# A change to a kernel

A Trainium2 kernel in raw Bass. Each change is traced through the code before it is run; then its result is given, and at the end why.

## The inputs

From the reference program:

~~~python
kernel_name = 'mk_flamingo_gated_d2_seqx_r4_f7f0a2'
~~~

The reference program's inputs, by name, type and shape:

~~~text
x: float32 [8, 256, 256]
ctx_1024: float32 [8, 120, 256]
mask_Bx1x1xS2_ff0: float32 [8, 1, 1, 120]
g_xattn: float32 [2]
g_ffn: float32 [2]
L0_xattn_Wq: float32 [256, 256]
L0_xattn_bq: float32 [256]
L0_xattn_Wk: float32 [256, 256]
L0_xattn_bk: float32 [256]
L0_xattn_Wv: float32 [256, 256]
L0_xattn_bv: float32 [256]
L0_xattn_Wo: float32 [256, 256]
L0_xattn_bo: float32 [256]
L0_ffn_router_w: float32 [256, 8]
L0_ffn_w_gate: float32 [8, 256, 688]
L0_ffn_w_up: float32 [8, 256, 688]
L0_ffn_w_down: float32 [8, 688, 256]
L1_xattn_Wq: float32 [256, 256]
L1_xattn_bq: float32 [256]
L1_xattn_Wk: float32 [256, 256]
L1_xattn_bk: float32 [256]
L1_xattn_Wv: float32 [256, 256]
L1_xattn_bv: float32 [256]
L1_xattn_Wo: float32 [256, 256]
L1_xattn_bo: float32 [256]
L1_ffn_router_w: float32 [8, 256]
L1_ffn_w1_all: float32 [8, 256, 256]
L1_ffn_w2_all: float32 [8, 256, 256]
~~~

## The kernel

This version passes the check below. Parts that the changes do not touch are left out, as marked.

~~~python
from contextlib import ExitStack
import concourse.bass as bass
from concourse import mybir
F32 = mybir.dt.float32
BF16 = mybir.dt.bfloat16
I32 = mybir.dt.int32
U32 = mybir.dt.uint32
ALU = mybir.AluOpType
ACT = mybir.ActivationFunctionType
X = mybir.AxisListType.X
P = 128
NEG = -1000000000.0
def need(eng, sem, value):
    if not isinstance(value, int) or value > 0:
        eng.wait_ge(sem, value)
def apart(eng, passed, *waits):
    for sem, v in waits:
        need(eng, sem, v)
    if any(not isinstance(v, int) for _, v in waits):
        eng.sem_inc(passed, 1)
def flamingo_kernel(nc, x, ctx_rows, mask, g_xattn, g_ffn, attn_w, attn_b, router_w, experts, out):
    NB, S, D = x.shape
    K = ctx_rows.shape[1]
    H = 16
    DH = D // H
    HP = P // DH
    KT = D // P
    NT = NB * S // P
    QT = S // P
    NE = router_w[0].shape[1]
    TOPK = 2
    CH = 4 * K
    HID = [experts[0][0].shape[2], experts[1][0].shape[2]]
    KD = [-(-h // P) for h in HID]
    MAX_BLOCKS = (NT * P * TOPK + NE * (P - 1)) // P
    REGION = NT * P + P
    UPW = [2 * HID[0], HID[1]]
    EW = [KT * UPW[l] + KD[l] * D for l in range(2)]
    U3 = 3
    assert MAX_BLOCKS % U3 == 0 and QT == 2 and KT == 2
    xs_dram = nc.dram_tensor("xs_dram", [NE * REGION, D], F32, kind="Internal").ap()
    ys_dram = nc.dram_tensor("ys_dram", [MAX_BLOCKS * P, D], F32, kind="Internal").ap()
    es = ExitStack()
    with es:
        def sb(name, shape, dt=F32):
            return es.enter_context(nc.sbuf_tensor(name, shape, dt))
        def sem(name):
            return es.enter_context(nc.semaphore(name))
# ... lines 49 to 55 left out
        bv = sb("bv", [P, 2, D])
        bo = sb("bo", [P, 2, D])
        gates = sb("gates", [P, 4])
        tg = sb("tg", [P, 4])
        mask3 = sb("mask3", [P, NB, K], BF16)
        ctx_sb = sb("ctx_sb", [P, D])
        ctxT = sb("ctxT", [P, KT, K])
        kT = sb("kT", [P, KT, K])
        v_tmp = sb("v_tmp", [P, D])
        v_pad = sb("v_pad", [P, H, 4 * DH])
        xn1 = sb("xn1", [P, QT, D])
        xn1T = sb("xn1T", [P, KT, S])
        qT = sb("qT", [P, KT, S])
        pT = sb("pT", [P, 2, 4 * P])
        rsums = sb("rsums", [P, KT, 2, P])
        cT = sb("cT", [P, KT, P])
        xn2 = sb("xn2", [P, QT, D])
        share = sb("share", [P, 3968])
        s_sb = share[:, 0:2 * HP * K].rearrange("p (h n) -> p h n", h=2)
        kbd = share[:, 2 * HP * K:4 * HP * K].rearrange("p (m h k) -> p m h k", m=2, h=HP)
        xg = share[:, 0:768].rearrange("p (u d) -> p u d", u=U3)
        xgT = share[:, 768:1024].rearrange("p (k n) -> p k n", k=KT)
        act_sb = share[:, 1024:1712]
        h_sb = share[:, 1712:2400]
# ... lines 80 to 82 left out
        p_buf = w_all[:, (NE - 1) * EW[0]:(NE - 1) * EW[0] + 2 * H * K].rearrange("p (q n) -> p q n", q=2)
# ... lines 84 to 126 left out
        ident = sb("ident", [P, P])
# ... lines 128 to 137 left out
        ps = es.enter_context(nc.psum_tensor("ps", [P, 8, 512], F32))
# ... lines 139 to 147 left out
        D_ga = sem("results_gathered")
        D_out = [sem(f"out_stored{i}") for i in range(2)]
        C_g = sem("consts_pool")
        C_v = sem("consts_vector")
        C_a = sem("gates_ready")
        p_k, p_xnT, p_q, p_v, p_ctx = (sem(n) for n in ("k_psum", "xn1T_psum", "q_psum", "v_psum", "ctxT_psum"))
        p_s, p_t, p_pv, p_o = (sem(n) for n in ("scores_psum", "probsT_psum", "ctx_chunk_psum", "o_psum"))
        p_x2, p_lg, p_rk = (sem(n) for n in ("xn2T_psum", "logits_psum", "rank_psum"))
        a_k, a_xnT, a_q, a_ctx = (sem(n) for n in ("k_sb_ready", "xn1T_ready", "q_ready", "ctxT_ready"))
        a_t, a_exp, a_x2, a_lg = (sem(n) for n in ("probsT_ready", "exp_ready", "xn2T_ready", "logits_ready"))
        d_v, d_max, d_sub, d_c = (sem(n) for n in ("v_ready", "max_ready", "shifted_ready", "cT_ready"))
        d_o, d_res, d_st2, d_mv2, d_xn2 = (sem(n) for n in ("o_read", "residual_ready", "stats2_ready", "meanvar2_ready", "xn2_ready"))
        d_st1, d_mv1, d_xn1 = (sem(n) for n in ("stats1_ready", "meanvar1_ready", "xn1_ready"))
        d_r1, d_mask, d_rk, d_slot, d_cum = (sem(n) for n in ("route_step", "mask_ready", "rank_read", "slots_ready", "cum_ready"))
        d_r2 = sem("route2_step")
        d_keep = sem("batch_kept")
        d_f = sem("final_route_step")
        d_rs = sem("inverse_sums_ready")
        d_m = sem("mask_split_step")
        d_tm = sem("top_max_ready")
        d_comb, d_c1, d_yn = (sem(n) for n in ("combined", "combine_step", "gather_index_ready"))
        g_kbd, g_ve2, g_rs2, g_ve1, g_rs1, g_vp = (sem(n) for n in (
            "kbd_ready", "vareps2", "rstd2_ready", "vareps1", "rstd1_ready", "vpad_ready"))
        f_cnt = sem("count_psum")
        f_exp = sem("top_exp_ready")
        b_x, b_up, b_h, b_hT, b_y = (sem(n) for n in ("blkT_psum", "up_psum", "h_used", "hT_psum", "y_psum"))
        e_x, e_act, e_hT, e_hTv, e_y, e_h = (sem(n) for n in ("blkT_ready", "act_ready", "hT_ready_a", "hT_ready_v", "y_ready", "h_ready"))
# ... lines 175 to 177 left out
        NSMALL = 2 * 5 + 3
        def run_steps(eng, l, step):
            step(-1, False, True, True, False)
            step(0, True, True, True, False)
            step(1, True, True, True, True)
            with eng.Fori(2, NB - 2) as b:
                step(b, True, True, True, True)
            step(NB - 2, True, True, False, True)
            step(NB - 1, True, False, False, True)
            step(NB, False, False, False, True)
        def run_blocks(eng, l, step):
            for j in range(U3 + 1):
                step(j, j % U3, (j - 1) // U3, j == 0, False)
            with eng.Fori(1, (MAX_BLOCKS - U3) // U3) as i:
                for u in range(U3):
                    step(U3 * i + (1 + u), (1 + u) % U3, i, False, False)
            for j in (MAX_BLOCKS - 2, MAX_BLOCKS - 1):
                step(j, j % U3, (j - 1) // U3, False, j == MAX_BLOCKS - 1)
        UP = [[(0, 0, 344), (1, HID[0], 344), (2, 344, 344), (3, HID[0] + 344, 344)], [(0, 0, HID[1])]]
        DOWN = [[(c, min(P, HID[l] - c * P)) for c in range(KD[l])] for l in range(2)]
        @block.sync
        def _(sp):
            xv = x.rearrange("b (t p) d -> p (b t) d", p=P)
            def load_ctx(l, b):
                sp.dma_start(ctx_sb[0:K, :], ctx_rows[b % NB if isinstance(b, int) else b, :, :]).then_inc(L_ctx, 16)
            def load_att(l):
                for i in (1, 0, 2, 3):
                    sp.dma_start(w_att[:, i, :, :], attn_w[l][i].rearrange("(k p) n -> p k n", p=P)).then_inc(L_w, 16)
            sp.dma_start(x_sb[:, 0:2, :], xv[:, 0:2, :]).then_inc(L_x[0], 16)
            sp.dma_start(ctx_sb[0:K, :], ctx_rows[0, :, :]).then_inc(L_ctx, 16)
            load_att(0)
            for l in range(2):
                q_b, k_b, v_b, o_b = attn_b[l]
                sp.dma_start(bq[:, l, :], q_b).then_inc(L_small, 16)
                sp.dma_start(bk[:, l, :], k_b).then_inc(L_small, 16)
                sp.dma_start(bv[:, l, :], v_b.unsqueeze(0).to_broadcast([P, D])).then_inc(L_small, 16)
                sp.dma_start(bo[:, l, :], o_b.unsqueeze(0).to_broadcast([P, D])).then_inc(L_small, 16)
                sp.dma_start(wr[:, l, :, :], router_w[l].rearrange("(k p) n -> p k n", p=P)).then_inc(L_small, 16)
            sp.dma_start(mask_bc, mask.unsqueeze(0).to_broadcast([P, NB, K])).then_inc(L_small, 16)
            sp.dma_start(gates[:, 0:2], g_xattn.unsqueeze(0).to_broadcast([P, 2])).then_inc(L_small, 16)
            sp.dma_start(gates[:, 2:4], g_ffn.unsqueeze(0).to_broadcast([P, 2])).then_inc(L_small, 16)
            for i, (a, z) in enumerate(((2, 4), (4, 8), (8, 16))):
                sp.dma_start(x_sb[:, a:z, :], xv[:, a:z, :]).then_inc(L_x[i + 1], 16)
            for l in range(2):
                with sp.Fori(1, NB) as b:
                    sp.wait_ge(p_ctx, NB * l + b)
                    sp.dma_start(ctx_sb[0:K, :], ctx_rows[bass.ds(b, 1), :, :].rearrange("b k d -> (b k) d")).then_inc(L_ctx, 16)
                sp.wait_ge(p_ctx, NB * (l + 1))
                if l == 0:
                    sp.dma_start(ctx_sb[0:K, :], ctx_rows[0, :, :]).then_inc(L_ctx, 16)
                    sp.wait_ge(p_o, NT)
                    load_att(1)
                sp.wait_ge(D_sc, 16 * TOPK * NT * (l + 1))
                sp.wait_ge(D_pad, 16 * NE * (l + 1))
                sp.wait_ge(d_f, 16 + 22 * l)
                def load_block(j, u):
                    J = MAX_BLOCKS * l + j
                    if not (isinstance(j, int) and j < U3):
                        sp.wait_ge(b_x, J - U3 + 1)
                    row = sp.value_load(xrow_i[0:1, bass.ds(j, 1)], min_val=0, max_val=NE * REGION - P)
                    sp.dma_start(xg[:, u, :], xs_dram[bass.ds(row, P), :]).then_inc(L_xg[u], 16)
                def store_block(j, u):
                    J = MAX_BLOCKS * l + j
                    sp.wait_ge(e_y, J + 1)
                    sp.dma_start(ys_dram[bass.ds(j * P, P), :], y_sb[:, u, :]).then_inc(D_y[u], 16)
                for j in range(U3):
                    load_block(j, j)
                with sp.Fori(1, MAX_BLOCKS // U3) as i:
                    for u in range(U3):
                        load_block(U3 * i + u, u)
                        store_block(U3 * i + (u - U3), u)
                for j in range(MAX_BLOCKS - U3, MAX_BLOCKS):
                    store_block(j, j % U3)
            ov = out.rearrange("b (t p) d -> p b t d", p=P)
            for b in range(NB):
                sp.wait_ge(d_comb, NT + 2 * (b + 1))
                sp.dma_start(ov[:, b, :, :], x_sb[:, 2 * b:2 * b + 2, :]).then_inc(D_out[b % 2], 16)
            sp.wait_ge(D_out[0], 16 * NB // 2)
            sp.wait_ge(D_out[1], 16 * NB // 2)
        @block.gpsimd
        def _(g):
            g.memset(ident[:], 0.0).then_inc(C_g, 1)
            g.memset(hmask[:], 1.0).then_inc(C_g, 1)
            g.memset(tri[:], 1.0).then_inc(C_g, 1)
            g.memset(ones[:], 1.0).then_inc(C_g, 1)
            g.memset(lower[:], 1.0).then_inc(C_g, 1)
            g.memset(mhalf[:], -0.5).then_inc(C_g, 1)
            g.wait_ge(C_g, 6)
            g.affine_select(out=ident[:], in_=ident[:], compare_op=ALU.not_equal, fill=1.0, base=0,
                            pattern=[[-1, P]], channel_multiplier=1).then_inc(C_g, 1)
            g.affine_select(out=hmask[:], in_=hmask[:], compare_op=ALU.is_ge, fill=0.0, base=0,
                            pattern=[[-DH, HP]], channel_multiplier=1).then_inc(C_g, 1)
            g.wait_ge(C_g, 8)
            g.affine_select(out=hmask[:], in_=hmask[:], compare_op=ALU.is_ge, fill=0.0, base=DH - 1,
                            pattern=[[DH, HP]], channel_multiplier=-1).then_inc(C_g, 1)
            g.affine_select(out=tri[:], in_=tri[:], compare_op=ALU.is_ge, fill=0.0, base=-1,
                            pattern=[[1, P]], channel_multiplier=-1).then_inc(C_g, 1)
            g.affine_select(out=lower[:], in_=lower[:], compare_op=ALU.is_ge, fill=0.0, base=-1,
                            pattern=[[1, NE], [-1, NE]], channel_multiplier=0).then_inc(C_g, 1)
            def ramp(t, n, step, base, per):
                return g.iota(t, pattern=[[step, n]], base=base, channel_multiplier=per,
                              allow_small_or_imprecise_dtypes=True)
            ramp(iota8[:], NE, 1, 0, 0)
            ramp(eR[:], NE, REGION, 0, 0)
            ramp(padbase[:], NE, REGION, 0, 1)
            ramp(thr[:], NT, P, 0, 0).then_inc(C_g, 1)
            ramp(jrow[:], MAX_BLOCKS, 1, 0, 0).then_inc(C_g, 1)
            g.memset(v_pad[:], 0.0).then_inc(C_g, 1)
            g.wait_ge(C_g, 14)
            for s in range(2):
                g.memset(v_pad[:, s::2, (2 + s) * DH:(3 + s) * DH], 1.0).then_inc(C_g, 1)
            def rstd(mv, ve, out_, ready, s_ve, v_ve, s_out):
                g.tensor_scalar(ve, mv, 1e-5, None, ALU.add).then_inc(s_ve, 1)
                g.wait_ge(s_ve, v_ve)
                g.tensor_tensor(out_, ve, ready, ALU.pow).then_inc(s_out, 1)
            for l in range(2):
                def ln1_rstd(B):
                    apart(g, g_passed, (d_mv1, 2 * B + 2))
                    rstd(mv1[:, :, 1], ve1[:], rstd1[:], mhalf[:], g_ve1, B + 1, g_rs1)
                def gather(B):
                    apart(g, g_passed, (d_yn, B + 1))
                    for t in range(2):
                        for k in range(TOPK):
                            g.indirect_dma_start(yg[:, 0, t, k, :], None, ys_dram,
                                                 bass.IndirectOffsetOnAxis(ap=ynow[:, t, k:k + 1], axis=0)
                                                 ).then_inc(D_ga, 16)
                def ln2_rstd(U, qt):
                    apart(g, g_passed, (d_mv2, U + 1))
                    rstd(mv2[:, qt, 1:2], ve2[:, qt:qt + 1], rstd2[:, qt:qt + 1], mhalf[:, 0:1], g_ve2, U + 1, g_rs2)
# ... lines 307 to 311 left out
                def step(b, cur, nxt, nn, prev):
                    B = NB * l + b
                    if nxt:
                        g.wait_ge(a_k, B + 2)
                        if cur:
                            g.wait_ge(p_s, 4 * B + 4)
                        g.tensor_tensor(kbd, kT[:, :, :].unsqueeze(2).to_broadcast([P, KT, HP, K]),
                                        hmask[:, :].unsqueeze(1).unsqueeze(3).to_broadcast([P, KT, HP, K]),
                                        ALU.mult).then_inc(g_kbd, 1)
                    if cur:
                        ln2_rstd(2 * B, 0)
                    if nn and l == 1:
                        gather(b + 2)
                    if prev:
                        apart(g, g_passed, (d_slot, B))
                        for t in range(2):
                            for k in range(TOPK):
                                g.indirect_dma_start(xs_dram, bass.IndirectOffsetOnAxis(ap=slot_now[:, t, k:k + 1], axis=0),
                                                     xn1[:, t, :], None).then_inc(D_sc, 16)
                    if cur:
                        ln2_rstd(2 * B + 1, 1)
                    if nxt:
                        apart(g, g_passed, (d_v, B + 2), (p_pv, 8 * B + 8 if cur else 0))
                        for s in range(2):
                            i = g.tensor_copy(v_pad[0:K, s::2, s * DH:(s + 1) * DH],
                                              v_tmp[0:K, :].rearrange("p (g s d) -> p s g d", s=2, d=DH)[:, s, :, :])
                        i.then_inc(g_vp, 1)
                    if nn:
                        ln1_rstd(B + 2)
# ... lines 341 to 357 left out
        def _(a):
# ... lines 359 to 379 left out
            for l in range(2):
                def ctx_evac(B):
                    a.wait_ge(p_ctx, B + 1)
                    if not (isinstance(B, int) and B == 0):
                        a.wait_ge(p_v, B)
                    a.copy(ctxT[:, :, :], ps[:, 7, 0:KT * K].rearrange("p (k n) -> p k n", k=KT)).then_inc(a_ctx, 1)
                def t_evac(U, c):
                    a.wait_ge(p_t, 4 * U + c + 1)
                    need(a, p_pv, 4 * U + c - 1)
                    a.copy(pT[0:K, c % 2, :], ps[0:K, 4 + c % 2, :]).then_inc(a_t, 1)
                def exp(U, qt, h):
                    a.wait_ge(d_sub, 2 * U + h + 1)
                    need(a, p_t, 4 * U - 4)
                    a.activation(p_buf[:, qt, h * HP * K:(h + 1) * HP * K], s_sb[:, h, :], ACT.Exp).then_inc(a_exp, 1)
                def x2_evac(U):
                    a.wait_ge(p_x2, U + 1)
                    need(a, p_lg, U)
                    a.copy(xn2T[:, :, :], ps[:, 7, 0:KT * P].rearrange("p (k n) -> p k n", k=KT)).then_inc(a_x2, 1)
                def lg_evac(U, B, qt):
                    a.wait_ge(p_lg, U + 1)
                    need(a, d_mask, B)
                    a.copy(logits[:, qt, :], ps[:, 7, 0:NE]).then_inc(a_lg, 1)
                ctx_evac(NB * l)
                def step(b, cur, nxt, nn, prev):
                    B = NB * l + b
                    U = 2 * B
                    if cur:
                        t_evac(U, 0)
                        t_evac(U, 1)
                    if nxt:
                        a.wait_ge(p_k, B + 2)
                        need(a, g_kbd, B + 1)
                        for m in range(KT):
                            i = a.activation(kT[:, m, :], ps[:, 7, m * K:(m + 1) * K], ACT.Identity, bias=bk[:, l, m:m + 1])
                        i.then_inc(a_k, 1)
                    if cur:
                        t_evac(U, 2)
                    if nxt:
                        a.wait_ge(p_xnT, B + 2)
                        need(a, p_q, B + 1)
                        a.copy(xn1T[:, :, :], ps[:, 7, :].rearrange("p (k n) -> p k n", k=KT)).then_inc(a_xnT, 1)
                    if cur:
                        t_evac(U, 3)
                    if nxt:
                        a.wait_ge(p_q, B + 2)
                        need(a, p_s, 4 * B + 4)
                        for m in range(KT):
                            i = a.activation(qT[:, m, :], ps[:, 7, m * S:(m + 1) * S], ACT.Identity,
                                             bias=bq4[:, l, m:m + 1], scale=0.25)
                        i.then_inc(a_q, 1)
                    if cur:
                        exp(U + 1, 1, 1)
                    if prev:
                        x2_evac(U - 1)
                        lg_evac(U - 1, B - 1, 1)
                    if nxt:
                        exp(U + 2, 0, 0)
                    if cur:
                        t_evac(U + 1, 0)
                        t_evac(U + 1, 1)
                    if nxt:
                        exp(U + 2, 0, 1)
                    if cur:
                        t_evac(U + 1, 2)
                        x2_evac(U)
                        t_evac(U + 1, 3)
                        lg_evac(U, B, 0)
                    if nxt:
                        exp(U + 3, 1, 0)
                    if nn:
                        ctx_evac(B + 2)
                run_steps(a, l, step)
                if l == 0:
                    a.wait_ge(p_t, 4 * NT)
                    a.wait_ge(p_lg, NT)
                    load_experts(0, [NE - 1])
                a.wait_ge(d_f, 17 + 22 * l)
                a.activation(top8[:, :, :], top8[:, :, :], ACT.Exp).then_inc(f_exp, 1)
                def blk(j, u, i, first, last):
                    J = MAX_BLOCKS * l + j
# ... lines 460 to 471 left out
                    n = min(4, KD[l])
                    a.copy(hT[:, 0:n, :], ps[:, 4, 0:n * P].rearrange("p (c n) -> p c n", c=n)).then_inc(e_hT, 1)
                run_blocks(a, l, blk)
                if l == 0:
# ... lines 476 to 478 left out
        def _(v):
            v.memset(cumb[:], 0.0).then_inc(C_v, 1)
            v.wait_ge(L_small, 16 * NSMALL)
            v.tensor_scalar(mask_bc, mask_bc, NEG, None, ALU.mult).then_inc(C_v, 1)
            v.memset(mask3[:], 0.0).then_inc(C_v, 1)
            v.wait_ge(C_a, 2)
            for l in range(2):
                v.tensor_scalar(bo[:, l, :], bo[:, l, :], tg[:, l:l + 1], None, ALU.mult).then_inc(C_v, 1)
            v.wait_ge(C_v, 5)
            for part in range(3):
# ... lines 489 to 492 left out
                v.wait_ge(d_m, 3 * part + 3)
            v.wait_ge(C_g, 14)
            for l in range(2):
                F = 22 * l
                def ln1_stats(B, b, loaded=None):
                    if loaded is not None:
                        v.wait_ge(loaded, 16)
                    for t in range(2):
                        v.bn_stats(st1[:, t, :], x_sb[:, 2 * b + t, :] if isinstance(b, int) else
                                   x_sb[:, bass.ds(2 * b + t, 1), :]).then_inc(d_st1, 1)
                    for t in range(2):
                        apart(v, d_passed, (d_st1, 2 * B + t + 1))
                        v.bn_aggr(mv1[:, t, :], st1[:, t, :]).then_inc(d_mv1, 1)
                def ln1_apply(B, b):
                    v.wait_ge(g_rs1, B + 1)
                    v.wait_ge(d_mv1, 2 * B + 2)
                    need(v, p_xnT, B)
                    need(v, D_sc, 64 * (B - 2))
                    for t in range(2):
                        i = v.tensor_scalar(xn1[:, t:t + 1, :], x_sb[:, bass.ds(2 * b + t, 1), :], mv1[:, t, 0:1],
                                            rstd1[:, t:t + 1], ALU.subtract, ALU.mult)
                    i.then_inc(d_xn1, 1)
                def combine(B, b):
                    v.wait_ge(D_ga, 64 * (B + 1))
                    for k in range(TOPK):
                        for t in range(2):
                            if k:
                                v.wait_ge(d_c1, 2 * B + t + 1)
                            xt = x_sb[:, bass.ds(2 * b + t, 1), :]
                            v.scalar_tensor_tensor(
                                out=xt, in0=yg[:, 0, t, k:k + 1, :], scalar=wcomb[:, bass.ds(2 * b + t, 1), k:k + 1].rearrange("p a b -> p (a b)"),
                                in1=xt, op0=ALU.mult, op1=ALU.add).then_inc(d_comb if k else d_c1, 1)
                def next_index(B, b):
                    apart(v, d_passed, (D_ga, 64 * B))
                    v.tensor_copy(ynow[:, :, :], yslot[:, bass.ds(2 * b, 2), :]).then_inc(d_yn, 1)
                def shift(U, h):
                    v.wait_ge(p_s, 2 * U + h + 1)
                    sps = ps[:, 2 * h:2 * h + 2, 0:CH].rearrange("p c (h k) -> p c h k", h=4)
                    s4 = s_sb[:, h, :].rearrange("p (c h k) -> p c h k", c=2, h=4)
                    m4 = mx[:, h, :].rearrange("p (c h) -> p c h", c=2)
                    need(v, a_exp, 2 * U + h - 1)
                    v.tensor_reduce(m4, sps, X, ALU.max).then_inc(d_max, 1)
                    v.wait_ge(d_max, 2 * U + h + 1)
                    v.tensor_tensor(s4, sps, m4.unsqueeze(3).to_broadcast([P, 2, 4, K]),
                                    ALU.subtract).then_inc(d_sub, 1)
                def divide(U):
                    v.wait_ge(p_pv, 4 * U + 4)
                    need(v, d_c, U)
                    both = ps[:, 6, :].rearrange("p (k g q) -> p k g q", k=KT, g=2)
                    for r0 in (0, 64):
                        v.reciprocal(rsums[r0:r0 + 32, :, :, :], both[r0 + 32:r0 + 64, :, :, :]).then_inc(d_rs, 1)
                    need(v, p_o, U)
                    v.wait_ge(d_rs, 2 * U + 2)
                    for g4 in range(4):
                        r0 = 64 * (g4 % 2)
                        i = v.tensor_tensor(cT[32 * g4:32 * g4 + 32, :, :], both[r0:r0 + 32, :, g4 // 2, :],
                                            rsums[r0:r0 + 32, :, g4 // 2, :], ALU.mult)
                    i.then_inc(d_c, 1)
                def residual(U, T, qt):
                    v.wait_ge(p_o, U + 1)
                    xt = x_sb[:, bass.ds(T, 1), :]
                    v.scalar_tensor_tensor(out=xt, in0=ps[:, 7, 0:D].unsqueeze(1), scalar=tg[:, l:l + 1], in1=xt,
                                           op0=ALU.mult, op1=ALU.add).then_inc(d_o, 1)
                    v.wait_ge(d_o, U + 1)
                    v.tensor_tensor(xt, xt, bo[:, l, :].unsqueeze(1), ALU.add).then_inc(d_res, 1)
                    apart(v, d_passed, (d_res, U + 1))
                    v.bn_stats(st2[:, qt, :], xt).then_inc(d_st2, 1)
                    apart(v, d_passed, (d_st2, U + 1))
                    v.bn_aggr(mv2[:, qt, :], st2[:, qt, :]).then_inc(d_mv2, 1)
                def keep(B, nxt):
                    if nxt:
                        v.wait_ge(p_xnT, B + 3)
                    need(v, D_sc, 64 * B)
                    v.wait_ge(d_xn2, 2 * B + 2)
                    v.tensor_copy(xn1[:, :, :], xn2[:, :, :]).then_inc(d_keep, 1)
                def ln2_apply(U, T, B, qt):
                    v.wait_ge(g_rs2, U + 1)
                    v.wait_ge(d_mv2, U + 1)
                    if qt == 0:
                        need(v, d_keep, B)
                    v.tensor_scalar(xn2[:, qt:qt + 1, :], x_sb[:, bass.ds(T, 1), :], mv2[:, qt, 0:1], rstd2[:, qt:qt + 1],
                                    ALU.subtract, ALU.mult).then_inc(d_xn2, 1)
                def route1(B, b):
                    apart(v, d_passed, (a_lg, 2 * B + 2))
# ... lines 577 to 586 left out
                    v.tensor_tensor(oh, iota8[:, :].unsqueeze(1).unsqueeze(1).to_broadcast([P, 2, TOPK, NE]),
                                    idxf[:, :, :].unsqueeze(3).to_broadcast([P, 2, TOPK, NE]), ALU.is_equal).then_inc(d_r1, 1)
                    v.wait_ge(d_r1, 7 * B + 7)
                    need(v, p_rk, B)
                    need(v, d_cum, 2 * B)
                    v.tensor_tensor(maskb[:, :, :], oh[:, :, 0, :], oh[:, :, 1, :], ALU.add).then_inc(d_mask, 1)
                def route2(B, b):
                    v.wait_ge(p_rk, B + 1)
                    v.tensor_tensor(rk[:, :, :], ps[:, 7, 0:2 * NE].rearrange("p (t e) -> p t e", t=2),
                                    eR[:, :].unsqueeze(1).to_broadcast([P, 2, NE]), ALU.add).then_inc(d_rk, 1)
                    v.wait_ge(d_rk, B + 1)
                    v.tensor_tensor(prod[:, :, :, :], onehot[:, bass.ds(2 * b, 2), :, :],
                                    rk[:, :, :].unsqueeze(2).to_broadcast([P, 2, TOPK, NE]), ALU.mult).then_inc(d_r2, 1)
                    v.tensor_tensor(cumb[:, :], cumb[:, :], maskb[:, 0, :], ALU.add).then_inc(d_cum, 1)
                    v.wait_ge(d_r2, 2 * B + 1)
                    v.tensor_reduce(slotf[:, bass.ds(2 * b, 2), :], prod[:, :, :, :], X, ALU.add).then_inc(d_r2, 1)
                    v.wait_ge(d_cum, 2 * B + 1)
                    v.tensor_tensor(cumb[:, :], cumb[:, :], maskb[:, 1, :], ALU.add).then_inc(d_cum, 1)
                    apart(v, d_passed, (d_r2, 2 * B + 2), (D_sc, 64 * B))
                    v.tensor_copy(slot_now[:, :, :], slotf[:, bass.ds(2 * b, 2), :]).then_inc(d_slot, 1)
                def value_bias(B):
                    v.wait_ge(p_v, B + 1)
                    need(v, g_vp, B)
                    v.tensor_tensor(v_tmp[0:K, :], ps[0:K, 7, 0:D], bv[0:K, l, :], ALU.add).then_inc(d_v, 1)
                if l == 1:
                    next_index(0, 0)
                    combine(0, 0)
                    v.wait_ge(d_comb, 2)
                ln1_stats(NB * l, 0, L_x[0] if l == 0 else None)
                ln1_apply(NB * l, 0)
                def step(b, cur, nxt, nn, prev):
                    B = NB * l + b
                    U = 2 * B
                    if nxt:
                        value_bias(B + 1)
                    if cur:
                        divide(U)
                    if nxt:
                        shift(U + 2, 0)
                    if prev:
                        route1(B - 1, b - 1)
                    if cur:
                        residual(U, 2 * b, 0)
                    if nxt:
                        shift(U + 2, 1)
                    if prev:
                        keep(B - 1, nxt)
                    if cur:
                        ln2_apply(U, 2 * b, B, 0)
                    if prev:
                        route2(B - 1, b - 1)
                    if nn and l == 1:
                        next_index(b + 2, b + 2)
                    if cur:
                        divide(U + 1)
                    if nxt:
                        shift(U + 3, 0)
                    if cur:
                        residual(U + 1, 2 * b + 1, 1)
                    if nxt:
                        shift(U + 3, 1)
                    if cur:
                        ln2_apply(U + 1, 2 * b + 1, B, 1)
                    if nn:
                        if l == 1:
                            combine(b + 2, b + 2)
                            apart(v, d_passed, (d_comb, 2 * (b + 2) + 2))
                        if l == 0 and not cur:
                            v.wait_ge(L_x[1], 16)
                        if l == 0 and cur and not prev:
                            v.wait_ge(L_x[2], 16)
                            v.wait_ge(L_x[3], 16)
                        ln1_stats(B + 2, b + 2)
                        ln1_apply(B + 2, b + 2)
# ... lines 661 to 666 left out
                v.wait_ge(d_f, F + 1)
                v.tensor_tensor(pad_i[:, :], cnt[:, :], padbase[:, :], ALU.add).then_inc(d_f, 1)
                c16 = cmpb[:, 0:NE * NT].rearrange("p (e t) -> p e t", e=NE)
                v.tensor_tensor(c16, cnt[:, :].unsqueeze(2).to_broadcast([P, NE, NT]),
                                thr[:, :].unsqueeze(1).to_broadcast([P, NE, NT]), ALU.is_gt).then_inc(d_f, 1)
                v.wait_ge(d_f, F + 3)
                v.tensor_reduce(nb[:, :], c16, X, ALU.add).then_inc(d_f, 1)
                v.wait_ge(d_f, F + 4)
                c8 = cmpb[:, 0:NE * NE].rearrange("p (e f) -> p e f", e=NE)
                v.tensor_tensor(c8, lower[:, :, :], bc(nb[:, :], NE), ALU.mult).then_inc(d_f, 1)
                v.wait_ge(d_f, F + 5)
                v.tensor_reduce(sbk[:, :], c8, X, ALU.add).then_inc(d_f, 1)
                v.wait_ge(d_f, F + 6)
                v.tensor_scalar(tot1[:, :], nb[:, NE - 1:NE], sbk[:, NE - 1:NE], -1.0, ALU.add, ALU.add).then_inc(d_f, 1)
                v.wait_ge(d_f, F + 7)
                v.tensor_scalar(jc[:, :], jrow[:, :], tot1[:, 0:1], None, ALU.min).then_inc(d_f, 1)
# ... lines 683 to 686 left out
                v.wait_ge(d_f, F + 9)
                v.tensor_reduce(be[:, :], cj, X, ALU.add).then_inc(d_f, 1)
                v.wait_ge(d_f, F + 10)
                v.tensor_tensor(cj, cj, bc(sbk[:, :], MAX_BLOCKS), ALU.mult).then_inc(d_f, 1)
                v.wait_ge(d_f, F + 11)
                v.tensor_reduce(sbx[:, :], cj, X, ALU.max).then_inc(d_f, 1)
                v.wait_ge(d_f, F + 12)
                v.tensor_tensor(jc[:, :], jc[:, :], sbx[:, :], ALU.subtract).then_inc(d_f, 1)
                v.wait_ge(d_f, F + 13)
                v.tensor_scalar(jc[:, :], jc[:, :], float(P), -float(REGION), ALU.mult, ALU.add).then_inc(d_f, 1)
                v.wait_ge(d_f, F + 14)
                v.scalar_tensor_tensor(out=xrow_i[:, :], in0=be[:, :], scalar=float(REGION), in1=jc[:, :],
                                       op0=ALU.mult, op1=ALU.add).then_inc(d_f, 1)
                v.tensor_scalar(woff_i[:, :], be[:, :], float(EW[l]), -float(EW[l]), ALU.mult, ALU.add).then_inc(d_f, 1)
                v.wait_ge(d_tm, l + 1)
                v.tensor_tensor(top8[:, :, :], top8[:, :, :], zsum[:, :].unsqueeze(2).to_broadcast([P, NT, 8]),
                                ALU.subtract).then_inc(d_f, 1)
                v.scalar_tensor_tensor(out=yoff[:, :], in0=sbk[:, :], scalar=float(P), in1=eR[:, :],
                                       op0=ALU.mult, op1=ALU.subtract).then_inc(d_f, 1)
                v.wait_ge(d_f, F + 18)
                c32 = cmpb[:, 0:NT * TOPK * NE].rearrange("p (n e) -> p n e", e=NE)
                v.tensor_tensor(c32, onehot[:, :, :, :].rearrange("p t k e -> p (t k) e"), bc(yoff[:, :], NT * TOPK),
                                ALU.mult).then_inc(d_f, 1)
                v.wait_ge(d_f, F + 19)
                v.tensor_reduce(yslot[:, :, :].rearrange("p t k -> p (t k)"), c32, X, ALU.add).then_inc(d_f, 1)
                v.wait_ge(d_f, F + 20)
                v.tensor_tensor(yslot[:, :, :], yslot[:, :, :], slotf[:, :, :], ALU.add).then_inc(d_f, 1)
                v.memset(cumb[:], 0.0).then_inc(d_f, 1)
                def blk(j, u, i, first, last):
                    J = MAX_BLOCKS * l + j
                    if first:
                        x_evac(J, j)
                    if l == 0:
                        for q in range(2):
# ... lines 721 to 723 left out
                            v.tensor_tensor(h_sb[:, 344 * q:344 * q + 344], act_sb[:, 344 * q:344 * q + 344],
                                            ps[:, 2 * q + 1, 0:344], ALU.mult).then_inc(e_h, 1)
                    else:
                        v.wait_ge(e_act, 2 * MAX_BLOCKS + j + 1)
                        v.wait_ge(b_hT, 2 * MAX_BLOCKS + j)
                        v.tensor_tensor(h_sb[:, 0:HID[1]], act_sb[:, 0:HID[1]], act_sb[:, 0:HID[1]], ALU.mult).then_inc(e_h, 1)
                    if not last:
                        x_evac(J + 1, j + 1)
# ... lines 732 to 741 left out
                def x_evac(J, j):
                    v.wait_ge(b_x, J + 1)
                    need(v, b_up, 4 * j if l == 0 else 4 * MAX_BLOCKS + j)
                    v.tensor_copy(xgT[:, :, :], ps[:, 7, 0:KT * P].rearrange("p (k n) -> p k n", k=KT)).then_inc(e_x, 1)
                def y_evac(J, u, i):
                    v.wait_ge(b_y, J + 1)
                    need(v, D_y[u], 16 * i + 16 * (MAX_BLOCKS // U3) * l)
                    v.tensor_copy(y_sb[:, u, :], ps[:, 6, 0:D]).then_inc(e_y, 1)
                v.wait_ge(f_exp, l + 1)
                e01 = top8[:, :, 0:TOPK]
                v.tensor_reduce(zsum[:, :], top8[:, :, :], X, ALU.add).then_inc(C_v, 1)
                v.tensor_tensor(wcomb[:, :, 0], top8[:, :, 0], top8[:, :, 1], ALU.add).then_inc(C_v, 1)
                v.wait_ge(C_v, 5 + 6 * l + 2)
                v.scalar_tensor_tensor(out=zsum[:, :], in0=zsum[:, :], scalar=1e-6 if l == 0 else 0.0, in1=wcomb[:, :, 0],
                                       op0=ALU.mult, op1=ALU.add).then_inc(C_v, 1)
                v.wait_ge(C_v, 5 + 6 * l + 3)
                v.reciprocal(zsum[:, :], zsum[:, :]).then_inc(C_v, 1)
                v.wait_ge(C_v, 5 + 6 * l + 4)
                v.tensor_scalar(zsum[:, :], zsum[:, :], tg[:, 2 + l:3 + l], None, ALU.mult).then_inc(C_v, 1)
                v.wait_ge(C_v, 5 + 6 * l + 5)
                v.tensor_tensor(wcomb[:, :, :], e01, zsum[:, :].unsqueeze(2).to_broadcast([P, NT, TOPK]), ALU.mult).then_inc(C_v, 1)
                v.wait_ge(C_v, 5 + 6 * l + 6)
                run_blocks(v, l, blk)
            with v.Fori(0, NB) as b:
                apart(v, d_passed, (D_ga, 64 * b + 64 * NB))
                v.tensor_copy(ynow[:, :, :], yslot[:, bass.ds(2 * b, 2), :]).then_inc(d_yn, 1)
                combine(b + NB, b)
        @block.tensor
        def _(t):
            t.wait_ge(C_g, 16)
            for l in range(2):
                def ctx_t(B):
                    t.wait_ge(L_ctx, 16 * (B + 1))
                    for k in range(KT):
                        i = t.transpose(ps[:, 7, k * K:(k + 1) * K], ctx_sb[0:K, k * P:(k + 1) * P], ident[0:K, 0:K])
                    i.then_inc(p_ctx, 1)
                def k_proj(B):
                    t.wait_ge(a_ctx, B + 1)
                    for m in range(KT):
                        for k in range(KT):
                            i = t.matmul(ps[:, 7, m * K:(m + 1) * K], w_att[:, 1, k, m * P:(m + 1) * P], ctxT[:, k, :],
                                         start=(k == 0), stop=(k == KT - 1))
                    i.then_inc(p_k, 1)
                def x_t(B):
                    t.wait_ge(d_xn1, B + 1)
                    t.wait_ge(a_k, B + 1)
                    for k in range(KT):
                        for q in range(QT):
                            i = t.transpose(ps[:, 7, k * S + q * P:k * S + (q + 1) * P], xn1[:, q, k * P:(k + 1) * P], ident[:, :])
                    i.then_inc(p_xnT, 1)
                def q_proj(B):
                    t.wait_ge(a_xnT, B + 1)
                    for m in range(KT):
                        for k in range(KT):
                            i = t.matmul(ps[:, 7, m * S:(m + 1) * S], w_att[:, 0, k, m * P:(m + 1) * P], xn1T[:, k, :],
                                         start=(k == 0), stop=(k == KT - 1))
                    i.then_inc(p_q, 1)
                def v_proj(B):
                    t.wait_ge(a_q, B + 1)
                    for k in range(KT):
                        i = t.matmul(ps[0:K, 7, 0:D], ctxT[:, k, :], w_att[:, 2, k, :], start=(k == 0), stop=(k == KT - 1))
                    i.then_inc(p_v, 1)
                def score(b, U, qt, c):
                    h = c // 2
                    if c % 2 == 0:
                        need(t, d_sub, 2 * U + h - 1)
                    if l == 0:
                        t.matmul(ps[:, c, 0:CH].rearrange("p (h k) -> p h k", h=4), ones[0:96, :],
                                 mask3[0:96, bass.ds(b, 1), :].to_broadcast([96, 4, K]), start=True, stop=False)
                    i = t.matmul(ps[:, c, 0:CH], qT[:, h, qt * P:(qt + 1) * P],
                                 kbd[:, h, 4 * (c % 2):4 * (c % 2) + 4, :], start=(l == 1), stop=True)
                    if c % 2 == 1:
                        i.then_inc(p_s, 1)
                def probs_t(U, qt, c):
                    if c % 2 == 0:
                        t.wait_ge(a_exp, 2 * U + c // 2 + 1)
                    need(t, a_t, 4 * U + c - 1)
                    for h in range(4):
                        i = t.transpose(ps[0:K, 4 + c % 2, h * P:(h + 1) * P],
                                        p_buf[:, qt, (4 * c + h) * K:(4 * c + h + 1) * K], ident[:, :])
                    i.then_inc(p_t, 1)
                def values(U, B, c):
                    t.wait_ge(a_t, 4 * U + c + 1)
                    if c == 0:
                        t.wait_ge(g_vp, B + 1)
                        need(t, d_c, U)
                    for h4 in range(4):
                        h = 4 * c + h4
                        g4 = (h % HP) // 2
                        col = 2 * (h // HP) + g4 // 2
                        i = t.matmul(ps[64 * (g4 % 2):64 * (g4 % 2) + 64, 6, col * P:(col + 1) * P], v_pad[0:K, h, :],
                                     pT[0:K, c % 2, h4 * P:(h4 + 1) * P], start=(h % 2 == 0), stop=(h % 2 == 1))
                    i.then_inc(p_pv, 1)
                def out_proj(U):
                    t.wait_ge(d_c, U + 1)
                    for k in range(KT):
                        i = t.matmul(ps[:, 7, 0:D], cT[:, k, :], w_att[:, 3, k, :], start=(k == 0), stop=(k == KT - 1))
                    i.then_inc(p_o, 1)
                def x2_t(U, qt):
                    t.wait_ge(d_xn2, U + 1)
                    for k in range(KT):
                        i = t.transpose(ps[:, 7, k * P:(k + 1) * P], xn2[:, qt, k * P:(k + 1) * P], ident[:, :])
                    i.then_inc(p_x2, 1)
                def route(U):
                    t.wait_ge(a_x2, U + 1)
                    for k in range(KT):
                        i = t.matmul(ps[:, 7, 0:NE], xn2T[:, k, :], wr[:, l, k, :], start=(k == 0), stop=(k == KT - 1))
                    i.then_inc(p_lg, 1)
                def ranks(B):
                    t.wait_ge(d_mask, B + 1)
                    need(t, d_cum, 2 * B)
                    t.matmul(ps[:, 7, 0:NE], tri[:, :], maskb[:, 0, :], start=True, stop=False)
                    t.matmul(ps[:, 7, 0:NE], ones[:, :], cumb[:, :], start=False, stop=True)
                    t.matmul(ps[:, 7, NE:2 * NE], tri[:, :], maskb[:, 1, :], start=True, stop=False)
                    t.matmul(ps[:, 7, NE:2 * NE], ones[:, :], maskb[:, 0, :], start=False, stop=False)
                    t.matmul(ps[:, 7, NE:2 * NE], ones[:, :], cumb[:, :], start=False, stop=True).then_inc(p_rk, 1)
# ... lines 858 to 863 left out
                def step(b, cur, nxt, nn, prev):
                    B = NB * l + b
                    U = 2 * B
# ... lines 867 to 874 left out
                    if nxt:
                        x_t(B + 1)
                    if cur:
                        values(U, B, 1)
                        probs_t(U, 0, 3)
                    if nxt:
                        q_proj(B + 1)
                    if cur:
                        values(U, B, 2)
                    if nxt:
                        v_proj(B + 1)
                    if cur:
                        values(U, B, 3)
                    if nxt:
                        t.wait_ge(g_kbd, B + 2)
                        t.wait_ge(a_q, B + 2)
                        score(b + 1, U + 2, 0, 0)
                    if prev:
                        if nxt:
                            t.wait_ge(d_v, B + 2)
                        x2_t(U - 1, 1)
                    if nxt:
                        score(b + 1, U + 2, 0, 1)
# ... lines 898 to 901 left out
                    if cur:
                        if prev:
                            t.wait_ge(a_lg, U)
                        else:
                            t.wait_ge(d_v, B + 2)
# ... lines 907 to 912 left out
                    if prev:
                        if cur:
                            t.wait_ge(d_o, U + 1)
                        else:
                            t.wait_ge(a_lg, U)
                        ranks(B - 1)
                    if cur:
                        values(U + 1, B, 0)
                        probs_t(U + 1, 1, 2)
                        if prev:
                            t.wait_ge(d_rk, B)
                        x2_t(U, 0)
                        values(U + 1, B, 1)
                        probs_t(U + 1, 1, 3)
                        values(U + 1, B, 2)
                        route(U)
                        values(U + 1, B, 3)
                    if nxt:
                        score(b + 1, U + 3, 1, 0)
                        score(b + 1, U + 3, 1, 1)
                        score(b + 1, U + 3, 1, 2)
                    if cur:
                        t.wait_ge(a_lg, U + 1)
                        out_proj(U + 1)
                    if nxt:
                        score(b + 1, U + 3, 1, 3)
                    if nn:
# ... lines 940 to 950 left out
                def block_t(j, u, i):
                    J = MAX_BLOCKS * l + j
                    t.wait_ge(L_xg[u], 16 * i + (16 + 16 * (MAX_BLOCKS // U3) * l))
                    need(t, e_x, J)
                    for k in range(KT):
                        i = t.transpose(ps[:, 7, k * P:(k + 1) * P], xg[:, u, k * P:(k + 1) * P], ident[:, :])
                    i.then_inc(b_x, 1)
                def up(j):
                    J = MAX_BLOCKS * l + j
# ... lines 960 to 983 left out
                def down(j):
                    J = MAX_BLOCKS * l + j
# ... lines 986 to 1005 left out
def kernel(**inputs):
# ... lines 1007 to 1011 left out
    def dram(name, a):
        a = np.ascontiguousarray(a)
        arrays[name] = a
        return nc.dram_tensor(name, a.shape, mybir.dt.from_np(a.dtype), kind="ExternalInput").ap()
    I = {k: np.asarray(v) for k, v in inputs.items()}
# ... lines 1017 to 1028 left out
    out = nc.dram_tensor("out", x.shape, F32, kind="ExternalOutput").ap()
# ... lines 1030 to 1034 left out
~~~

## The check

Each version is built for the chip and then run in the instruction-level simulator with its race detector on. The run must end, and the outputs must be finite and agree with the reference within bounds. A version can fail by a data race, a semaphore race, a deadlock, NaN or inf, wrong values, a read of memory that it has not written, or a refusal by the build. The simulator fills memory that was never written with NaN and refuses most reads of bytes that still belong to an earlier tile. The race detector takes semaphore waits and drains, with what follows from them, as order. Queue order serves between TensorE's matmuls and transposes, except in the row-tile case below; on another engine it does not order a compute instruction's write after an earlier compute instruction's read, whatever the distance. It also counts as data races, when nothing orders them, two engines on one PSUM bank and 32-partition quadrant, reads included; two matmuls from different row tiles of one tiling mode into one bank and quadrant; and two Pool instructions in which different Q7 cores both read or both write the same 16 partitions, the cores being counted from each operand's start partition. A wait on an engine's compute instruction covers its earlier compute instructions. Most reads of SBUF or PSUM bytes last written under another tensor's name are refused, padding included.

## Change 1, to the kernel above

~~~diff
--- before.py
+++ after.py
@@ -62,12 +62,15 @@
         ctxT = sb("ctxT", [P, KT, K])
         kT = sb("kT", [P, KT, K])
         v_tmp = sb("v_tmp", [P, D])
-        v_pad = sb("v_pad", [P, H, 4 * DH])
+        v_pad = sb("v_pad", [P, H, 2 * DH])
         xn1 = sb("xn1", [P, QT, D])
         xn1T = sb("xn1T", [P, KT, S])
         qT = sb("qT", [P, KT, S])
         pT = sb("pT", [P, 2, 4 * P])
-        rsums = sb("rsums", [P, KT, 2, P])
+        rT = sb("rT", [P, KT, P])
+        rsum = sb("rsum", [P, QT, H])
+        rinv = sb("rinv", [P, QT, H])
+        rinv16 = sb("rinv16", [P, H, DH])
         cT = sb("cT", [P, KT, P])
         xn2 = sb("xn2", [P, QT, D])
         share = sb("share", [P, 3968])
@@ -154,7 +157,7 @@
         p_s, p_t, p_pv, p_o = (sem(n) for n in ("scores_psum", "probsT_psum", "ctx_chunk_psum", "o_psum"))
         p_x2, p_lg, p_rk = (sem(n) for n in ("xn2T_psum", "logits_psum", "rank_psum"))
         a_k, a_xnT, a_q, a_ctx = (sem(n) for n in ("k_sb_ready", "xn1T_ready", "q_ready", "ctxT_ready"))
-        a_t, a_exp, a_x2, a_lg = (sem(n) for n in ("probsT_ready", "exp_ready", "xn2T_ready", "logits_ready"))
+        a_t, a_exp, a_rt, a_x2, a_lg = (sem(n) for n in ("probsT_ready", "exp_ready", "rinvT_ready", "xn2T_ready", "logits_ready"))
         d_v, d_max, d_sub, d_c = (sem(n) for n in ("v_ready", "max_ready", "shifted_ready", "cT_ready"))
         d_o, d_res, d_st2, d_mv2, d_xn2 = (sem(n) for n in ("o_read", "residual_ready", "stats2_ready", "meanvar2_ready", "xn2_ready"))
         d_st1, d_mv1, d_xn1 = (sem(n) for n in ("stats1_ready", "meanvar1_ready", "xn1_ready"))
@@ -162,7 +165,7 @@
         d_r2 = sem("route2_step")
         d_keep = sem("batch_kept")
         d_f = sem("final_route_step")
-        d_rs = sem("inverse_sums_ready")
+        d_sum, d_ri, a_re, p_rt = (sem(n) for n in ("sums_ready", "rinv_ready", "rinv_spread", "rinvT_psum"))
         d_m = sem("mask_split_step")
         d_tm = sem("top_max_ready")
         d_comb, d_c1, d_yn = (sem(n) for n in ("combined", "combine_step", "gather_index_ready"))
@@ -283,9 +286,6 @@
             ramp(thr[:], NT, P, 0, 0).then_inc(C_g, 1)
             ramp(jrow[:], MAX_BLOCKS, 1, 0, 0).then_inc(C_g, 1)
             g.memset(v_pad[:], 0.0).then_inc(C_g, 1)
-            g.wait_ge(C_g, 14)
-            for s in range(2):
-                g.memset(v_pad[:, s::2, (2 + s) * DH:(3 + s) * DH], 1.0).then_inc(C_g, 1)
             def rstd(mv, ve, out_, ready, s_ve, v_ve, s_out):
                 g.tensor_scalar(ve, mv, 1e-5, None, ALU.add).then_inc(s_ve, 1)
                 g.wait_ge(s_ve, v_ve)
@@ -399,6 +399,14 @@
                     a.wait_ge(p_lg, U + 1)
                     need(a, d_mask, B)
                     a.copy(logits[:, qt, :], ps[:, 7, 0:NE]).then_inc(a_lg, 1)
+                def spread(U, qt):
+                    a.wait_ge(d_ri, 2 * U + 2)
+                    need(a, p_rt, U)
+                    a.copy(rinv16[:, :, :], rinv[:, qt, :].unsqueeze(2).to_broadcast([P, H, DH])).then_inc(a_re, 1)
+                def rt_evac(U):
+                    a.wait_ge(p_rt, U + 1)
+                    need(a, d_c, U)
+                    a.copy(rT[:, :, :], ps[:, 6, KT * P:2 * KT * P].rearrange("p (k q) -> p k q", k=KT)).then_inc(a_rt, 1)
                 ctx_evac(NB * l)
                 def step(b, cur, nxt, nn, prev):
                     B = NB * l + b
@@ -406,6 +414,7 @@
                     if cur:
                         t_evac(U, 0)
                         t_evac(U, 1)
+                        spread(U, 0)
                     if nxt:
                         a.wait_ge(p_k, B + 2)
                         need(a, g_kbd, B + 1)
@@ -429,6 +438,7 @@
                         i.then_inc(a_q, 1)
                     if cur:
                         exp(U + 1, 1, 1)
+                        rt_evac(U)
                     if prev:
                         x2_evac(U - 1)
                         lg_evac(U - 1, B - 1, 1)
@@ -444,6 +454,8 @@
                         x2_evac(U)
                         t_evac(U + 1, 3)
                         lg_evac(U, B, 0)
+                        spread(U + 1, 1)
+                        rt_evac(U + 1)
                     if nxt:
                         exp(U + 3, 1, 0)
                     if nn:
@@ -535,19 +547,20 @@
                     v.wait_ge(d_max, 2 * U + h + 1)
                     v.tensor_tensor(s4, sps, m4.unsqueeze(3).to_broadcast([P, 2, 4, K]),
                                     ALU.subtract).then_inc(d_sub, 1)
+                def totals(U, qt, h):
+                    v.wait_ge(a_exp, 2 * U + h + 1)
+                    hs = slice(h * HP, (h + 1) * HP)
+                    v.tensor_reduce(rsum[:, qt, hs], p_buf[:, qt, h * HP * K:(h + 1) * HP * K]
+                                    .rearrange("p (h k) -> p h k", h=HP), X, ALU.add).then_inc(d_sum, 1)
+                    v.wait_ge(d_sum, 2 * U + h + 1)
+                    need(v, a_re, U - 1)
+                    v.reciprocal(rinv[:, qt, hs], rsum[:, qt, hs]).then_inc(d_ri, 1)
                 def divide(U):
                     v.wait_ge(p_pv, 4 * U + 4)
-                    need(v, d_c, U)
-                    both = ps[:, 6, :].rearrange("p (k g q) -> p k g q", k=KT, g=2)
-                    for r0 in (0, 64):
-                        v.reciprocal(rsums[r0:r0 + 32, :, :, :], both[r0 + 32:r0 + 64, :, :, :]).then_inc(d_rs, 1)
+                    v.wait_ge(a_rt, U + 1)
                     need(v, p_o, U)
-                    v.wait_ge(d_rs, 2 * U + 2)
-                    for g4 in range(4):
-                        r0 = 64 * (g4 % 2)
-                        i = v.tensor_tensor(cT[32 * g4:32 * g4 + 32, :, :], both[r0:r0 + 32, :, g4 // 2, :],
-                                            rsums[r0:r0 + 32, :, g4 // 2, :], ALU.mult)
-                    i.then_inc(d_c, 1)
+                    v.tensor_tensor(cT[:, :, :], ps[:, 6, 0:KT * P].rearrange("p (k q) -> p k q", k=KT), rT[:, :, :],
+                                    ALU.mult).then_inc(d_c, 1)
                 def residual(U, T, qt):
                     v.wait_ge(p_o, U + 1)
                     xt = x_sb[:, bass.ds(T, 1), :]
@@ -620,6 +633,7 @@
                     if nxt:
                         value_bias(B + 1)
                     if cur:
+                        totals(U + 1, 1, 1)
                         divide(U)
                     if nxt:
                         shift(U + 2, 0)
@@ -637,6 +651,9 @@
                         route2(B - 1, b - 1)
                     if nn and l == 1:
                         next_index(b + 2, b + 2)
+                    if nxt:
+                        totals(U + 2, 0, 0)
+                        totals(U + 2, 0, 1)
                     if cur:
                         divide(U + 1)
                     if nxt:
@@ -647,6 +664,8 @@
                         shift(U + 3, 1)
                     if cur:
                         ln2_apply(U + 1, 2 * b + 1, B, 1)
+                    if nxt:
+                        totals(U + 3, 1, 0)
                     if nn:
                         if l == 1:
                             combine(b + 2, b + 2)
@@ -768,7 +787,7 @@
                 combine(b + NB, b)
         @block.tensor
         def _(t):
-            t.wait_ge(C_g, 16)
+            t.wait_ge(C_g, 14)
             for l in range(2):
                 def ctx_t(B):
                     t.wait_ge(L_ctx, 16 * (B + 1))
@@ -828,10 +847,16 @@
                     for h4 in range(4):
                         h = 4 * c + h4
                         g4 = (h % HP) // 2
-                        col = 2 * (h // HP) + g4 // 2
-                        i = t.matmul(ps[64 * (g4 % 2):64 * (g4 % 2) + 64, 6, col * P:(col + 1) * P], v_pad[0:K, h, :],
+                        i = t.matmul(ps[32 * g4:32 * g4 + 32, 6, (h // HP) * P:(h // HP + 1) * P], v_pad[0:K, h, :],
                                      pT[0:K, c % 2, h4 * P:(h4 + 1) * P], start=(h % 2 == 0), stop=(h % 2 == 1))
                     i.then_inc(p_pv, 1)
+                def rinv_t(U):
+                    t.wait_ge(a_re, U + 1)
+                    need(t, a_rt, U)
+                    for k in range(KT):
+                        i = t.transpose(ps[:, 6, (KT + k) * P:(KT + k + 1) * P],
+                                        rinv16[:, k * HP:(k + 1) * HP, :].rearrange("p h d -> p (h d)"), ident[:, :])
+                    i.then_inc(p_rt, 1)
                 def out_proj(U):
                     t.wait_ge(d_c, U + 1)
                     for k in range(KT):
@@ -881,6 +906,7 @@
                         q_proj(B + 1)
                     if cur:
                         values(U, B, 2)
+                        rinv_t(U)
                     if nxt:
                         v_proj(B + 1)
                     if cur:
@@ -925,6 +951,7 @@
                         values(U + 1, B, 1)
                         probs_t(U + 1, 1, 3)
                         values(U + 1, B, 2)
+                        rinv_t(U + 1)
                         route(U)
                         values(U + 1, B, 3)
                     if nxt:
~~~

### Trace

1. The hunks in order.
- Buffers: `v_pad` shrinks to 2*DH per head. `rsums` goes; `rT`, `rsum`, `rinv`, `rinv16` come.
- Semaphores: `a_rt`, `d_sum`, `d_ri`, `a_re`, `p_rt` are added and `d_rs` goes.
- Pool: `g.wait_ge(C_g, 14)` and the two memsets of ones go.
- ScalarE: `spread` (rinv to rinv16) and `rt_evac` (bank 6, columns 256..511, to rT) are added, each called twice per step.
- VectorE: `totals` is added and `divide` is rewritten over bank 6, columns 0..255.
- TensorE: the first wait drops to 14. `values` writes 32-partition groups in bank 6, columns 0..255. `rinv_t` writes bank 6, columns 256..511, after `values(..., 2)` of each unit.

2. C_g count: 6 memsets, 2 selects (8), 3 selects (11), `thr` 12, `jrow` 13, `v_pad` 14. The wait of 14 on TensorE is right. Does the Pool copy into `v_pad` still follow its memset? It waits for `d_v`, and VectorE increments that only after its own `v.wait_ge(C_g, 14)`, so that wait closes it. The `kbd` product needs `hmask`. It waits for `a_k`, which follows `p_k`, which follows TensorE's `t.wait_ge(C_g, 14)`; ordered.

3. Shapes. DH = 16, HP = 8, H = 16. A head's `v_pad` row is 32 columns wide, with the copy at `s*DH:(s+1)*DH`, 0..15 or 16..31. The output is `ps[32*g4:32*g4+32]`, 32 partitions, a legal column tile. Head pairs (even start, odd stop) share one group, and each group closes before the next. Row h*16+d of the transposed `rinv16[:, k*HP:(k+1)*HP, :]` matches cT's row 32*g4 + s*16 + d. The values agree. `divide` takes one PSUM input and one SBUF input, which is legal for VectorE.

4. Does a transpose in bank 6 between `values` chunks spoil an accumulation? It clears has_written bits, but no group is open between chunk 2 and chunk 3. Chunk 3's even heads use start=True. No harm to the numbers.

5. `totals` and its buffers. `rinv[:, qt]` for U was last read by `spread(U-2)`, which makes a_re U-1; `need(v, a_re, U - 1)` covers it. Does `exp(U+2, 0, 0)` overwrite `p_buf` before `totals(U, 0, 0)` has read it? ScalarE has passed `spread(U, 0)` with `a.wait_ge(d_ri, 2*U + 2)` earlier in the step, and that follows both totals of U. Likewise `exp(U+3, 1, 0)` comes after `spread(U+1, 1)`. Both are closed.

6. First trips of the new chain. In step(-1) VectorE runs shift(0,0), shift(0,1), then totals(0,0,0) and totals(0,0,1), waiting for a_exp 1 and 2. ScalarE's exp(0,0,0) and exp(0,0,1) need only d_sub 1 and 2. So d_ri reaches 2. In step(0) ScalarE does t_evac(0,0), t_evac(0,1), then `spread(0,0)`, giving a_re = 1. TensorE's rinv_t(0) waits for a_re >= 1 and passes; p_rt becomes 1.

7. Bank 6 between engines. TensorE's printed order in step(0) is values(0,0,2), rinv_t(0), v_proj(1), values(0,0,3). ScalarE's order is t_evac(0,3), the q activations, exp(1,1,1), rt_evac(0). Is values(0,0,3) ordered against rt_evac(0)?
- values(0,0,3) waits only for `a_t` >= 4, from t_evac(0,3), which precedes rt_evac. v_proj(1) before it adds `a_q` >= 2, also earlier than rt_evac. Neither puts it after the read.
- rt_evac(0) waits for `p_rt` >= 1, from rinv_t(0), which TensorE issues before values(0,0,3). Its `need(a, d_c, 0)` is void. Earlier ScalarE waits (p_q 2, d_sub 4) come from work that does not follow values(0,0,3). Nothing puts it before the read.

8. The footprints. values(0,0,3) handles heads 12..15: h % HP = 4..7, g4 = 2 and 3, so partitions 64..127 and columns 128..255 of bank 6. rt_evac reads `ps[:, 6, 256:512]` on all 128 partitions. The columns are disjoint, but the bank is the same and quadrants 2 and 3 are shared. The Trainium skill's PSUM page says that a TensorE write with a ScalarE read in one bank and quadrant collides whichever columns are touched. `divide` waits for p_pv and a_rt, but it sits downstream of both and orders neither against the other. This is a data race at the first unit, and both instructions are reached. The second half repeats it with rt_evac(U+1) and values(U+1,B,3).

9. Middle of step(0), second unit. TensorE: values(1,0,2), `rinv_t(U + 1)`, `route(U)`, values(1,0,3). rinv_t(1) waits for `a_re` >= 2. The second a_re increment is spread(1,1). On ScalarE that comes after `lg_evac(U, B, 0)`, which waits for `p_lg` >= 1. That increment is route(0), behind rinv_t(1) on TensorE. So TensorE waits for ScalarE's spread while ScalarE waits for TensorE's route: a cycle on every schedule, since both are in-order streams. No other printed line increments p_lg or a_re.

10. Which is met first? The hang is in the second half of step(0). The unordered pair of steps 7 and 8 belongs to unit 0, and rt_evac(0) stands in ScalarE's queue well before lg_evac(0,0,0). values(0,0,3) stands before rinv_t(1). Both therefore run before the engines block. The pair has no semaphore path in either direction, so a detector that goes by order sees it on every schedule, not only on an unlucky one.

11. Remaining places. Space: `rsums` falls by 2048 bytes and `v_pad` by 2048 bytes per partition. rT adds 1024, rinv16 1024 and rsum with rinv 256, so the total shrinks. The left-out parts of TensorE's `step` (lines 867 to 874, 898 to 901, 907 to 912 and the first lines of 940 to 950) lie outside the stretch from values(U,B,1) to values(U,B,3) and cannot order that pair.

12. Weighing. Two faults are certain: the bank-6 race of rt_evac against the third values chunk, and the rinv_t/route cycle with spread/lg_evac. The race is met earlier in the run, so it is the forecast. A report only at the end of the run would show the hang instead, which is the main alternative.

Verdict before the run: it fails with a data race (chance of passing: 2 in 100).

### Result

The version failed with a data race.

~~~text
PsumBankConflict: PSUM bank conflict (core 0): PE WRITE(ps) and the earlier Activation READ(ps) both use PSUM bank 6, partitions 64-95, and nothing orders them: the earlier instruction is Activation instruction #52 and engine PE is only synchronized with Activation instructions through #50.
Prior Instruction I-1077 : ACT TensorCopy wait:S[rinvT_psum]>=1 out=[dt.float32@rT_set:[[256, 128], [1, 256]]] in=[dt.float32@ps_set+3328:[[4096, 128], [1, 256]]]  update:S[rinvT_ready]++1
Current Instruction I-4349 :  PE Matmult wait:S[probsT_ready]>=4 out=[dt.float32@ps_set+265344:[[4096, 32], [1, 128]]] in=[dt.float32@pT_set+512:[[1024, 120], [1, 128]], dt.float32@v_pad_set+384:[[512, 120], [1, 32]]] start_tensor_calc=True stop_tensor_calc=False tile_size=(128, 32) tile_position=(0, 64) 
~~~

## Trying a fix

Steps 7 and 8 found it: PE I-4349 is `values(0,0,3)`, waiting only for `probsT_ready` >= 4; ACT I-1077 is `rt_evac(0)`, #52, beyond PE's #50. They share bank 6, partitions 64-95. `rinv_t` must follow the last chunk, which also breaks step 9's cycle.

~~~diff
--- before.py
+++ after.py
@@ -907,9 +907,9 @@
                     if cur:
                         values(U, B, 2)
+                    if nxt:
+                        v_proj(B + 1)
+                    if cur:
+                        values(U, B, 3)
                         rinv_t(U)
-                    if nxt:
-                        v_proj(B + 1)
-                    if cur:
-                        values(U, B, 3)
                     if nxt:
                         t.wait_ge(g_kbd, B + 2)
@@ -952,7 +952,7 @@
                         probs_t(U + 1, 1, 3)
                         values(U + 1, B, 2)
-                        rinv_t(U + 1)
                         route(U)
                         values(U + 1, B, 3)
+                        rinv_t(U + 1)
                     if nxt:
                         score(b + 1, U + 3, 1, 0)
~~~

`rt_evac` waits for `p_rt`, now incremented after all four chunks; the next unit's chunk 0 waits for `d_c`, behind `a_rt`. `route(U)` now precedes the wait on `spread(U + 1, 1)`, so the cycle opens. Counts and space do not change. The remaining risk is in the left-out TensorE lines, or a same-engine order that the removed `d_rs` waits supplied. A pass is likely. Chance of passing: 84 in 100.

The patched version passed the check.

The run confirms that with both moves the race is gone and the program ends; it was not run on a chip. The patch cures the fault: `p_rt` now follows all four chunks. It gives up the overlap of the last chunk with the evacuation, and that overlap is the fault itself. The first move is not the only way to order the pair: a wait in `rt_evac` for `p_pv` >= 4U + 4 would order it too, but it would leave step 9's cycle. Neither move was tested alone, and no run showed step 9's cycle. No printed place needs the same mend, and the left-out TensorE lines raised no fault.

## Why change 1 failed

The rule is that of the check, and of the Trainium skill's PSUM page: two engines may not be unordered in one bank and quadrant, even at disjoint columns. Before the change only `divide` read bank 6 in the attention steps; it waited for `p_pv` >= 4U + 4, and the next unit's first chunk waited for `d_c`. The page gives `PSUM_COLLISION`, status 1004 and mostly wrong data for such an overlap on a chip.

The trace in hindsight. The forecast of a data race was right. Steps 7 and 8 decided it and hold. The result bears out step 10 on which fault shows first and rules out the alternative that step 12 kept open. Step 9's cycle was not seen in a run; the code supports it, since both streams are in order. The patched version lacks it, because `route(U)` now precedes `rinv_t(U + 1)`. Step 11 places the left-out stretches only by position, which the printed lines support.

To carry over. When a change puts a second use with its own reader on another engine into a PSUM bank that a chunked matmul sequence fills, check that every chunk into the shared bank and quadrants is ordered against that reader, even at disjoint columns: either the reader's wait covers the chunk, or the chunk waits for the reader. Check too that the new wait does not stand ahead of work its own producer needs.
